# A change to a kernel

A Trainium2 kernel in raw Bass. Each change is traced through the code before it is run; then its result is given, and at the end why.

## The inputs

The reference program's inputs, by name, type and shape:

~~~text
x: float32 [4, 64, 128, 128]
L0_conv_fg_w1: float32 [16, 64]
L0_conv_fg_w2: float32 [64, 16]
L0_conv_q_w: float32 [64, 64]
L0_conv_q_b: float32 [64]
L0_conv_sr1_w: float32 [64, 64, 8, 8]
L0_conv_sr1_b: float32 [64]
L0_conv_ln1_g: float32 [64]
L0_conv_ln1_b: float32 [64]
L0_conv_kv1_w: float32 [64, 128]
L0_conv_kv1_b: float32 [128]
L0_conv_sr2_w: float32 [64, 64, 16, 16]
L0_conv_sr2_b: float32 [64]
L0_conv_ln2_g: float32 [64]
L0_conv_ln2_b: float32 [64]
L0_conv_kv2_w: float32 [64, 128]
L0_conv_kv2_b: float32 [128]
L0_conv_dw_w: float32 [64, 1, 3, 3]
L0_conv_proj_w: float32 [64, 64]
L0_conv_proj_b: float32 [64]
L1_conv_gn1_w: float32 [64]
L1_conv_gn1_b: float32 [64]
L1_conv_afno_w1: float32 [2, 4, 16, 16]
L1_conv_afno_b1: float32 [2, 4, 16]
L1_conv_afno_w2: float32 [2, 4, 16, 16]
L1_conv_afno_b2: float32 [2, 4, 16]
L1_conv_gn2_w: float32 [64]
L1_conv_gn2_b: float32 [64]
L1_conv_fe_w: float32 [64, 64]
L1_conv_fe_b: float32 [64]
L1_conv_g1_w: float32 [128, 64]
L1_conv_g1_b: float32 [128]
L1_conv_bn1_g: float32 [128]
L1_conv_bn1_b: float32 [128]
L1_conv_bn1_rm: float32 [128]
L1_conv_bn1_rv: float32 [128]
L1_conv_ca_w1: float32 [8, 128]
L1_conv_ca_b1: float32 [8]
L1_conv_ca_w2: float32 [128, 8]
L1_conv_ca_b2: float32 [128]
L1_conv_g2_w: float32 [64, 128]
L1_conv_g2_b: float32 [64]
L1_conv_bn2_g: float32 [64]
L1_conv_bn2_b: float32 [64]
L1_conv_bn2_rm: float32 [64]
L1_conv_bn2_rv: float32 [64]
L1_conv_g3_w: float32 [16, 64]
L1_conv_g3_b: float32 [16]
L1_conv_shared_w: float32 [2, 64, 64]
L1_conv_shared_b: float32 [2, 64]
L1_conv_expert_w: float32 [16, 64, 64]
L1_conv_expert_b: float32 [16, 64]
L2_conv_w1: float32 [64, 64, 20, 20]
L3_conv_spa_in_w: float32 [256, 64]
L3_conv_spa_conv_w: float32 [128, 1, 4]
L3_conv_spa_conv_b: float32 [128]
L3_conv_spa_xproj_w: float32 [36, 128]
L3_conv_spa_dt_w: float32 [128, 4]
L3_conv_spa_dt_b: float32 [128]
L3_conv_spa_A_log: float32 [128, 16]
L3_conv_spa_D: float32 [128]
L3_conv_spa_out_w: float32 [64, 128]
L3_conv_spe_in_w: float32 [32, 8]
L3_conv_spe_conv_w: float32 [16, 1, 4]
L3_conv_spe_conv_b: float32 [16]
L3_conv_spe_xproj_w: float32 [33, 16]
L3_conv_spe_dt_w: float32 [16, 1]
L3_conv_spe_dt_b: float32 [16]
L3_conv_spe_A_log: float32 [16, 16]
L3_conv_spe_D: float32 [16]
L3_conv_spe_out_w: float32 [8, 16]
L3_conv_spa_gn_w: float32 [64]
L3_conv_spa_gn_b: float32 [64]
L3_conv_spe_gn_w: float32 [64]
L3_conv_spe_gn_b: float32 [64]
L3_conv_att_w: float32 [2]
~~~

## The kernel

This version passes the check below. Parts that the changes do not touch are left out, as marked.

~~~python
import math
from contextlib import ExitStack
import numpy as np
import concourse.bass as bass
from concourse import mybir
F32 = mybir.dt.float32
BF16 = mybir.dt.bfloat16
ALU = mybir.AluOpType
ACT = mybir.ActivationFunctionType
AX = mybir.AxisListType
B, C, H, W = 4, 64, 128, 128
WF = W // 2 + 1
HW = H * W
# ... lines 14 to 16 left out
class Stage:
# ... lines 18 to 24 left out
        for sem in self.numbers:
# ... lines 26 to 28 left out
    def sb(self, name, shape, dt=F32):
        return self.ctx.enter_context(self.nc.sbuf_tensor(f"{self.name}_{name}", shape, dt))
    def ps(self, name, shape, dt=F32):
        return self.ctx.enter_context(self.nc.psum_tensor(f"{self.name}_{name}", shape, dt))
    def sem(self, name):
        sem = self.sems.enter_context(self.nc.semaphore(f"{self.name}_{name}"))
        self.numbers.append(sem)
        return sem
# ... lines 37 to 40 left out
def turns(eng, n):
    def run(body):
        body(0)
        if n > 1:
            with eng.Fori(1, n) as j:
                body(j)
# ... lines 47 to 83 left out
        (rows_done, rows_copied, spec_done, spec_copied, squared, summed, rooted) = (
            st.sem(n) for n in ("rows_done", "rows_copied", "spec_done", "spec_copied", "squared", "summed", "rooted"))
# ... lines 86 to 324 left out
NH, HD = 4, 16
# ... lines 326 to 330 left out
def keys_and_values(nc, xs, ident, ln, wk, bk, part_rows, wv, dwv, k_out, v_out):
    PC, NCH = 80, 4
    with Stage(nc, "kv") as st:
# ... lines 334 to 427 left out
            def link(ins):
                seen[0] += 1
                ins.then_inc(step, 1)
                dve.wait_ge(step, seen[0])
# ... lines 432 to 480 left out
        def _(act):
# ... lines 482 to 489 left out
            for n in range(4 * NH):
                act.wait_ge(k_done, n + 1)
                for m, (u, v) in enumerate(((0, NK1), (NK1, NK))):
                    nc.scalar.activation(kf[:, n, u:v], p_k[n % 2][:, u:v], ACT.Identity,
                                         bias=bks[:, m, n % NH:n % NH + 1]).then_inc(k_ready, 1)
# ... lines 495 to 498 left out
def patches_and_queries(nc, xf, w1, w2, bias, wq, bq, ident, xs, qp):
    HALF, QC, NQ, NX, NP, START = HW // 2, 512, B * HW // 1024, 8, 4, 44
# ... lines 501 to 503 left out
    with Stage(nc, "patch") as st:
        xr = st.sb("x", [128, B * HALF])
        wb = st.sb("wb", [128, 3, 32, C])
# ... lines 507 to 518 left out
        w_used, summed, copied, ready, xs_stored = (st.sem(n) for n in ("w_used", "summed", "copied", "ready", "xs_stored"))
# ... lines 520 to 633 left out
def attention(nc, x, qp, kd, vdr, ident, wp, bp, den, x1, st1):
    QC, T = 512, 4
# ... lines 636 to 639 left out
    HEAD = 2
    NV = 10
    GROUPS = (range(0, 4), range(4, 8), range(8, 10))
# ... lines 643 to 664 left out
    with Stage(nc, "attention") as st:
# ... lines 666 to 773 left out
        def _(pe):
# ... lines 775 to 806 left out
            def product(c, g):
                last = GROUPS[g][-1]
# ... lines 809 to 862 left out
        def _(act):
# ... lines 864 to 874 left out
            def copy_out(c):
# ... lines 876 to 1042 left out
def fourier_mlp(nc, low, st1, gmat, gwb, sign, w1, w2, bias, modes, gn_out):
    K2 = MD * MD
    with Stage(nc, "mlp") as st:
# ... lines 1046 to 1091 left out
        def _(dve):
            seen = [0]
            def link(ins):
                seen[0] += 1
                ins.then_inc(step, 1)
                dve.wait_ge(step, seen[0])
# ... lines 1098 to 1100 left out
            for b in range(B):
                last = nc.vector.bn_aggr(mv[:, b, :], stt[:, b].rearrange("p m s -> p (m s)"))
# ... lines 1103 to 1120 left out
            for b in range(B):
                last = nc.vector.tensor_scalar(xs[:, b, :], xs[:, b, :], ab[:, 0, b:b + 1], None, ALU.mult)
# ... lines 1123 to 1146 left out
        def _(act):
# ... lines 1148 to 1155 left out
            for j in range(NCK // 2):
                for s in range(2):
                    act.wait_ge(o_done[s], j + 1)
                    dst = os[:, j, :, 16 * s:16 * s + 16].rearrange("p k m -> p m k")
                    nc.scalar.activation(dst, p_o[s][:, :].rearrange("p (m k) -> p m k", m=16), ACT.Identity,
                                         bias=bs[:, 1:2]).then_inc(o_ready[s], 1)
# ... lines 1162 to 1249 left out
def second_residual(nc, x1, y, gn1, hr, st2):
    xv = x1.rearrange("(a p) c h w -> (p c) a (h w)", a=2)
    yv = y.rearrange("(a p c) h w -> (p c) a (h w)", a=2, p=2)
    with Stage(nc, "resid") as st:
# ... lines 1254 to 1278 left out
        def _(act):
            act.wait_ge(a1_ready, 1)
            for a in range(2):
                @turns(act, NCK1 // 2)
                def _(j):
                    for s in range(2):
                        act.wait_ge(x_in[s], 16 * (a * NCK1 // 2) + 16 * j + 16)
                        act.wait_ge(added[s], a * NCK1 // 2 + j)
                        nc.scalar.activation(ts[:, s, :], xs[:, s, :], ACT.Identity, scale=a1[:, a:a + 1],
                                             bias=ab[:, 1, a:a + 1]).then_inc(scaled[s], 1)
# ... lines 1289 to 1312 left out
def features(nc, hr, st2, gmat, gwb, fe_w, fe_b, feats, mean_out):
    NF = HW // 512
    with Stage(nc, "feats") as st:
# ... lines 1316 to 1357 left out
        def _(dve):
            seen = [0]
            def link(ins):
                seen[0] += 1
                ins.then_inc(step, 1)
                dve.wait_ge(step, seen[0])
            for a in range(2):
                last = nc.vector.bn_aggr(mv[:, a, :], st2[:, a].rearrange("p m s -> p (m s)"))
# ... lines 1366 to 1418 left out
NE, TOP, NSH = 16, 4, 2
NX = NSH + TOP
def routing(nc, mean, g1w, bn1, ca1, ca1b, ca2, ca2b, g2w, bn2, g3w, g3b, before, sel_out, wts_out):
    with Stage(nc, "route") as st:
# ... lines 1423 to 1444 left out
        hot = st.sb("hot", [B, TOP, NE])
# ... lines 1446 to 1469 left out
        def _(dve):
            seen = [0]
            def link(ins):
                seen[0] += 1
                ins.then_inc(step, 1)
                dve.wait_ge(step, seen[0])
# ... lines 1476 to 1497 left out
            for k in range(TOP):
                nc.vector.tensor_scalar(hot[:, k, :], rank[:, :], float(k), None, ALU.is_equal).then_inc(hot_ready, 1)
# ... lines 1500 to 1522 left out
        def _(act):
# ... lines 1524 to 1528 left out
            nc.scalar.activation(h1[:, :], p[0][:, 0:B], ACT.Gelu, scale=s1[:, 0:1], bias=s1[:, 1:2]).then_inc(active, 1)
            act.wait_ge(product, 2)
            nc.scalar.activation(ca[:, :], p[1][0:8, 0:B], ACT.Gelu, bias=c1b[:, 0:1]).then_inc(active, 1)
            act.wait_ge(product, 3)
            nc.scalar.activation(sg[:, :], p[2][:, 0:B], ACT.Sigmoid, scale=2.0, bias=c2b[:, 0:1]).then_inc(active, 1)
            act.wait_ge(product, 4)
            nc.scalar.activation(h2[:, :], p[3][0:64, 0:B], ACT.Gelu, scale=s2[:, 0:1], bias=s2[:, 1:2]).then_inc(active, 1)
            act.wait_ge(ready, 2)
            nc.scalar.activation(ex[:, :], val[:, :], ACT.Exp, scale=0.5, bias=nb[:, 0:1]).then_inc(raised, 1)
def experts(nc, hr, feats, sel, wts, we, be, ws, bs, out1):
# ... lines 1539 to 1541 left out
    with Stage(nc, "experts") as st:
        wes = st.sb("wes", [128, C, NE])
        bes = st.sb("bes", [128, NE])
        hot = st.sb("hot", [128, 2, TOP, NE])
# ... lines 1546 to 1548 left out
        bx = st.sb("bx", [128, 2, NX])
# ... lines 1550 to 1555 left out
        summed = [st.sem(f"summed{k}") for k in range(NX)]
# ... lines 1557 to 1564 left out
        def _(sp):
            for dst, src in ((wes[:, :, :], we), (bes[:, :], be)):
                sp.dma_start(dst, src).then_inc(loaded, 16)
            for a in range(2):
                sp.dma_start(wx[:, a, 0:NSH, :], ws).then_inc(loaded, 16)
                sp.dma_start(bx[:, a, 0:NSH], bs).then_inc(loaded, 16)
# ... lines 1571 to 1579 left out
            def store(a, j, s):
                sp.wait_ge(summed[NX - 1], a * N * 2 + 2 * j + s + 1)
# ... lines 1582 to 1598 left out
        def _(act):
            act.wait_ge(w_ready, 1)
            for a in range(2):
                @turns(act, N)
                def _(j):
                    for s in range(2):
                        n = a * N * 2 + 2 * j + s
                        for k in range(NX):
                            act.wait_ge(x_done, n * NX + k + 1)
                            nc.scalar.activation(p_x[k][:, :], p_x[k][:, :], ACT.Gelu, bias=bx[:, a, k:k + 1]).then_inc(x_ready, 1)
        @block.tensor
        def _(pe):
            pe.wait_ge(w_ready, 1)
            for a in range(2):
                @turns(pe, N)
                def _(j):
                    for s in range(2):
                        n = a * N * 2 + 2 * j + s
                        pe.wait_ge(f_in[s], 16 * (a * N + j) + 16)
                        for k in range(NX):
                            pe.wait_ge(summed[k], n)
# ... lines 1620 to 1622 left out
        def _(dve):
            seen = [0]
            def link(ins):
                seen[0] += 1
                ins.then_inc(step, 1)
                dve.wait_ge(step, seen[0])
            dve.wait_ge(loaded, 16 * 14)
            dve.wait_ge(zeroed, 2)
            for a in range(2):
                for k in range(TOP):
                    link(nc.vector.tensor_tensor(pk[:, :, :], wes[:, :, :], hot[:, a, k, :].unsqueeze(1).broadcast_to([128, C, NE]), ALU.mult))
                    for q in range(2):
                        r = slice(64 * q, 64 * q + 64)
                        last = nc.vector.tensor_reduce(wx[r, a, NSH + k, 64 * q:64 * q + 64], pk[r], AX.X, ALU.add)
# ... lines 1637 to 1640 left out
            for a in range(2):
                last = nc.vector.tensor_reduce(bx[:, a, NSH:NX], pb[:, a], AX.X, ALU.add)
                if a == 0:
                    link(last)
            last.then_inc(w_ready, 1)
            for a in range(2):
                @turns(dve, N)
                def _(j):
                    for s in range(2):
                        n = a * N * 2 + 2 * j + s
                        dve.wait_ge(stored[s], 16 * (a * N + j))
                        for k in range(NX):
                            dve.wait_ge(x_ready, n * NX + k + 1)
                            if k:
                                dve.wait_ge(summed[k - 1], n + 1)
                            part = os[:, s, :] if k else hr[:, a, bass.ds((2 * j + s) * 512, 512)]
                            nc.vector.scalar_tensor_tensor(os[:, s, :], p_x[k][:, :], gx[:, a, k:k + 1], part,
                                                           ALU.mult, ALU.add).then_inc(summed[k], 1)
M2 = 20
KEPT = 69
PADX = 36
def hartley_modes(nc, low, t_re, t_im, half, wm, mixc, modes, x2):
    M3 = M2 + 1
    with Stage(nc, "modes2") as st:
# ... lines 1665 to 1714 left out
            def link(ins):
                seen[0] += 1
                ins.then_inc(step, 1)
                dve.wait_ge(step, seen[0])
# ... lines 1719 to 1761 left out
        def _(act):
            @turns(act, M2 // 2)
            def _(j):
                for s in range(2):
                    act.wait_ge(o_done[s], j + 1)
                    nc.scalar.activation(o[:, :, :, bass.ds(2 * j + s, 1)].rearrange("p b k m -> p b (k m)"),
                                         p_o[s][:, 0:M2 * B].rearrange("p (k b) -> p b k", b=B), ACT.Copy).then_inc(o_copied[s], 1)
LX = B * H * KEPT
FULL = KEPT - 4
ST = 16
TK, CG, DE = 8, 8, 16
TD = TK * DE
def after(eng, sem, n):
    if not (isinstance(n, int) and n <= 0):
        eng.wait_ge(sem, n)
RA = 7
NA = RA * KEPT
NF = RA * FULL
NCA = -(-B * H // RA)
LXP = NCA * NA
JUMP = 36
SHIFT = KEPT - JUMP - 1
STEADY = W // 2 - 4
def stream(eng, n, unroll, head, tail, *parts):
    def fixed(i):
        for lag, part in parts:
            c = i - lag
            if 0 <= c < n:
                part(c, c % unroll, c // unroll)
    for i in range(head):
        fixed(i)
    with eng.Fori(0, (n - head) // unroll - 1) as j:
        for s in range(unroll):
            for lag, part in parts:
                c = head + s - lag
                part(j * unroll + c, c % unroll, j + c // unroll)
    for i in range(n - unroll, n + tail):
        fixed(i)
def spatial_mamba(nc, x2, w_in, w_conv, w_z, conv_b, w_xd, w_dt, dt_b, w_brep, w_crep, w_b, a_log, a_log2, skip_d, w_out, one_hot, fold, ident,
                  steady, ys, xf2):
    NC, UA, HEAD, NBL, NP = NCA, 4, 10, 16, 8
    OWN = 3
    FED = [j for j in range(NP) if j != OWN]
    ND = len(FED)
    with Stage(nc, "spa") as st:
# ... lines 1807 to 1812 left out
        wd = st.sb("wd", [128, 128])
        db = st.sb("db", [128, 2])
        wbr = st.sb("wbr", [128, 128])
        wcr = st.sb("wcr", [128, 128])
        wb = st.sb("wb", [128, ST])
        av = st.sb("av", [128, ST])
        av2 = st.sb("av2", [128, NBL])
# ... lines 1820 to 1822 left out
        hot = st.sb("hot", [128, 4, 128])
        fd = st.sb("fd", [128, 4, 32])
        idt = st.sb("idt", [128, 128])
        c0 = st.sb("c0", [128, 8])
        xrep = st.sb("xrep", [128, 128])
        a0 = st.sb("a0", [128, ST])
        b0 = st.sb("b0", [128, ST])
        jump = st.sb("jump", [128, ST])
        jump2 = st.sb("jump2", [128, NBL])
        xt = st.sb("xt", [128, UA, NA + 4])
        fold60 = st.sb("fold60", [128, RA])
        sg = st.sb("sg", [128, 2, NA])
        xz = st.sb("xz", [128, UA, 2, NA])
        soft = st.sb("soft", [128, NA])
        relu = st.sb("relu", [128, NA])
# ... lines 1838 to 1845 stand in the diff
        uc = st.sb("uc", [128, 2, NA])
        y2 = st.sb("y2", [128, NA])
# ... lines 1848 to 1854 stand in the diff
        (loaded, step, setup_act, setup_pe, w_ready, zeroed, jump_ready, jump_out, jump_in) = (
            st.sem(n) for n in ("loaded", "step", "setup_act", "setup_pe", "w_ready", "zeroed", "jump_ready", "jump_out", "jump_in"))
        (dt_done, x_done, z_done, b_done, c_done, x_read, z_read, soft_step, soft_ready, b_copied, c_copied) = (
            st.sem(n) for n in ("dt_done", "x_done", "z_done", "b_done", "c_done", "x_read", "z_read", "soft_step", "soft_ready",
# ... lines 1859 to 1866 stand in the diff
        def rows(t):
            return t.rearrange("p (r w) -> p r w", w=KEPT)
        def full(t):
            return rows(t)[:, :, 0:FULL]
        def jumps(t):
# ... lines 1872 to 1877 stand in the diff
        def _(sp):
            def load(c, s):
                for q in range(2):
                    sp.dma_start(xt[q * C:(q + 1) * C, s, 0:NA + 3], x2[:, bass.ds(c * NA + (PADX - SHIFT - 3 - q), NA + 3)]).then_inc(x_in[s], 16)
            def next_load(c, s, r):
                if isinstance(c, int) and c + UA >= NC:
                    return
                sp.wait_ge(z_done, c + 1)
                load(c + UA, s)
            def spread_own(c, s, r):
                sp.wait_ge(u_ready, c + 1)
                for e in range(2):
                    i = 32 * (2 * (OWN % 2) + e) + 8 * (OWN // 2)
                    sp.dma_start(uc[:, e, :], du[i:i + 8, s % 2, 1, :].unsqueeze(1).broadcast_to([8, ST, NA])).then_inc(u_in, 16)
            def store(c, s, r):
                sp.wait_ge(out_copied, c + 1)
# ... lines 1894 to 1897 left out
            for dst, src in ((wi[:, :, :], w_in), (wc[:, :, :], w_conv), (wz[:, :], w_z), (cb[:, 0:1], conv_b), (wxd[:, :], w_xd),
                             (wdt[:, :], w_dt), (db[:, 0:1], dt_b), (wbr[:, :], w_brep), (wcr[:, :], w_crep), (wb[:, :], w_b), (av[:, :], a_log),
                             (av2[:, :], a_log2), (dd[:, :], skip_d), (wo[:, :], w_out), (hot[:, :, :], one_hot), (fd[:, :, :], fold),
                             (idt[:, :], ident)):
                sp.dma_start(dst, src).then_inc(loaded, 16)
            for s in range(UA):
                load(s, s)
            sp.wait_ge(jump_ready, 1)
            sp.dma_start(steady.rearrange("(d s) -> d s", s=ST), jump[:, :]).then_inc(jump_out, 16)
# ... lines 1907 to 1910 left out
            stream(sp, NC, UA, HEAD, 4, (0, keep_x), (0, next_load), (1, spread_own), (3, store))
            for s in range(2):
                sp.wait_ge(stored[s], 16 * (NC // 2))
            for s in range(UA):
                sp.wait_ge(x_kept[s], 16 * ((NC + UA - 1 - s) // UA))
        @block.gpsimd
        def _(pool):
            nc.gpsimd.memset(fold60[:, :], float(STEADY)).then_inc(zeroed, 1)
            pool.wait_ge(zeroed, 1)
            nc.gpsimd.memset(hs[:, :, 0:SHIFT], 0.0).then_inc(zeroed, 1)
# ... lines 1921 to 1924 left out
            def step_sizes(c, s, r):
                pool.wait_ge(soft_ready, c + 1)
                after(pool, dt_spread, (c - 1) * NP)
                after(pool, u_spread, (c - 1) * ND)
                after(pool, u_in, (c - 1) * 32)
                d, e = du[:, s % 2, 0, :], du[:, s % 2, 1, :]
                nc.gpsimd.tensor_tensor(d, soft[:, :], relu[:, :], ALU.add).then_inc(dt_step, 1)
                pool.wait_ge(dt_step, 2 * c + 1)
                pool.wait_ge(activated, c + 1)
                after(pool, bx_pool, c)
                nc.gpsimd.tensor_tensor(e, d, xz[:, s, 0, :], ALU.mult).then_inc(u_ready, 1)
                pool.wait_ge(u_ready, c + 1)
                nc.gpsimd.tensor_tensor(jumps(d), jumps(d), fold60[:, :], ALU.mult).then_inc(dt_step, 1)
            def weigh(j0, j1):
                def run(c, s, r):
# ... lines 1940 to 1964 stand in the diff
                after(pe, soft_step, 3 * c - 1)
                nc.tensor.matmul(p_x[:, 0:NA], wi[:, 0, :], xt[:, s, 3:3 + NA], start=True, stop=False)
                nc.tensor.matmul(p_x[:, 0:NA], wi[:, 1, :], xt[:, s, 1:1 + NA], start=False, stop=True).then_inc(x_done, 1)
            def project_z(c, s, r):
                pe.wait_ge(x_kept[s], 16 * r + 16)
                pe.wait_ge(x_read, 2 * c + 2)
                nc.tensor.matmul(p_x[:, 0:NA], wz[:, :], xt[0:C, s, 3:3 + NA], start=True, stop=True).then_inc(z_done, 1)
            def derive_dt(c, s, r):
                pe.wait_ge(activated, c + 1)
                after(pe, c_copied, c)
                nc.tensor.matmul(p_x[:, 0:NA], wd[:, :], xz[:, s, 0, :], start=True, stop=True).then_inc(dt_done, 1)
            def derive_b(c, s, r):
                if isinstance(c, int):
                    pe.wait_ge(z_read, 2 * min(c + 2, NC))
                else:
                    pe.wait_ge(z_read, 2 * c + 4)
                pe.wait_ge(soft_step, 3 * c + 2)
                nc.tensor.matmul(p_x[:, 0:NA], wbr[:, :], xz[:, s, 0, :], start=True, stop=True).then_inc(b_done, 1)
            def derive_c(c, s, r):
                pe.wait_ge(b_copied, c + 1)
                nc.tensor.matmul(p_x[:, 0:NA], wcr[:, :], xz[:, s, 0, :], start=True, stop=True).then_inc(c_done, 1)
# ... lines 1986 to 1996 stand in the diff
                def run(c, s, r):
                    pe.wait_ge(u_ready, c + 1)
                    after(pe, bx_ready, c * ND + FED.index(j))
                    for e in range(2):
                        g = 2 * (j % 2) + e
                        v = slice(32 * g, 32 * g + 32)
                        mm = nc.tensor.matmul(p_u[:, e, 0:NA], hot[v, j // 2, :], du[v, s % 2, 1, :], start=True, stop=True)
                    mm.then_inc(u_spread, 1)
                return run
            def skip(c, s, r):
                after(pe, out_copied, c)
                nc.tensor.matmul(p_y[:, 0:NA], dg[:, :], xz[:, s, 0, :], start=True, stop=False)
            def total(q):
                def run(c, s, r):
                    pe.wait_ge(weighted, c * NP + (2 * q + 2))
                    for g in range(4):
                        mm = nc.tensor.matmul(p_y[32 * g:32 * g + 32, 0:NA], fd[:, q, :], hc[:, (4 * q + g) % 8, :], start=False, stop=(q == 3))
                    mm.then_inc(summed, 1)
                return run
            def project_out(c, s, r):
                pe.wait_ge(y_ready, c + 1)
                nc.tensor.matmul(p_y[0:C, 0:NA], wo[:, :], y2[:, :], start=True, stop=True).then_inc(out_done, 1)
            stream(pe, NC, UA, HEAD, 4,
# ... lines 2020 to 2028 left out
        def _(act):
# ... lines 2030 to 2032 left out
            def link(ins):
                seen[0] += 1
                ins.then_inc(setup_act, 1)
                act.wait_ge(setup_act, seen[0])
            link(nc.scalar.activation(av[:, :], av[:, :], ACT.Exp))
            act.wait_ge(step, 1)
            link(nc.scalar.activation(c0[:, 2:3], cb[:, 1:2], ACT.Exp))
# ... lines 2040 to 2047 stand in the diff
            link(nc.scalar.activation(a0[:, :], av[:, :], ACT.Exp, scale=c0[:, 6:7]))
            link(nc.scalar.activation(av2[:, :], av2[:, :], ACT.Exp))
            act.wait_ge(w_ready, 1)
            def read_x(c, s, r):
                act.wait_ge(x_done, c + 1)
                after(act, activated, c)
                after(act, y_ready, c - UA + 1)
                after(act, summed, 4 * (c - UA + 1))
                nc.scalar.activation(xz[:, s, 0, :], p_x[:, 0:NA], ACT.Identity, bias=cb[:, 0:1]).then_inc(x_read, 1)
                nc.scalar.activation(sg[:, 0, :], p_x[:, 0:NA], ACT.Exp, scale=-1.0, bias=cb[:, 1:2]).then_inc(x_read, 1)
            def read_z(c, s, r):
                act.wait_ge(z_done, c + 1)
                nc.scalar.activation(xz[:, s, 1, :], p_x[:, 0:NA], ACT.Copy).then_inc(z_read, 1)
                nc.scalar.activation(sg[:, 1, :], p_x[:, 0:NA], ACT.Exp, scale=-1.0).then_inc(z_read, 1)
            def sigmoid_ln(c, s, r):
                act.wait_ge(x_read, 2 * c + 2)
                act.wait_ge(z_read, 2 * c + 2)
                nc.scalar.activation(sg[:, :, :], sg[:, :, :], ACT.Ln, bias=1.0).then_inc(sig_step, 1)
            def sigmoid_exp(c, s, r):
                act.wait_ge(sig_step, c + 1)
                nc.scalar.activation(sg[:, :, :], sg[:, :, :], ACT.Exp, scale=-1.0).then_inc(sig_ready, 1)
            def softplus_in(c, s, r):
                act.wait_ge(dt_done, c + 1)
                after(act, dt_step, 2 * c - 1)
                nc.scalar.activation(soft[:, :], p_x[:, 0:NA], ACT.Abs, bias=db[:, 0:1]).then_inc(soft_step, 1)
                nc.scalar.activation(relu[:, :], p_x[:, 0:NA], ACT.Relu, bias=db[:, 0:1]).then_inc(soft_step, 1)
            def softplus_out(c, s, r):
                act.wait_ge(soft_step, 3 * c + 2)
                nc.scalar.activation(soft[:, :], soft[:, :], ACT.Exp, scale=-1.0).then_inc(soft_step, 1)
                act.wait_ge(soft_step, 3 * c + 3)
                nc.scalar.activation(soft[:, :], soft[:, :], ACT.Ln, bias=1.0).then_inc(soft_ready, 1)
            def copy_b(c, s, r):
                act.wait_ge(b_done, c + 1)
                after(act, bx_ready, ND * (c - 1))
                after(act, bx_pool, c - 1)
                nc.scalar.activation(br[:, s % 2, :], p_x[:, 0:NA], ACT.Copy).then_inc(b_copied, 1)
            def copy_c(c, s, r):
                act.wait_ge(c_done, c + 1)
                after(act, weighted, NP * (c - 1))
                nc.scalar.activation(cr2[:, s % 2, :], p_x[:, 0:NA], ACT.Copy).then_inc(c_copied, 1)
            def decay(j0, j1):
# ... lines 2089 to 2095 stand in the diff
                if isinstance(c, int):
                    after(act, stored[s % 2], 16 * (c // 2))
# ... lines 2098 to 2105 stand in the diff
            seen = [0]
            def link(ins):
                seen[0] += 1
                ins.then_inc(step, 1)
                dve.wait_ge(step, seen[0])
            dve.wait_ge(loaded, LOADS)
            link(nc.vector.tensor_scalar(cb[:, 1:2], cb[:, 0:1], -1.0, None, ALU.mult))
            dve.wait_ge(setup_act, 4)
            link(nc.vector.tensor_tensor(c0[:, 0:2], cb[:, 0:1].broadcast_to([128, 2]), c0[:, 2:3].broadcast_to([128, 2]), ALU.mult))
            link(nc.vector.tensor_copy(xrep[:, :], c0[:, 0:1].broadcast_to([128, 128])))
            dve.wait_ge(setup_pe, 1)
            link(nc.vector.tensor_copy(wd[:, :], p_d[0][:, 0:128]))
            link(nc.vector.tensor_scalar(av[:, :], av[:, :], -1.0, None, ALU.mult))
            dve.wait_ge(setup_act, 7)
# ... lines 2120 to 2126 stand in the diff
                e = slice(a * ST // 2, (a + 1) * ST // 2)
                wide = [128, ST // 2, STEADY]
                link(nc.vector.tensor_copy(a60[:, a], a0[:, e].unsqueeze(2).broadcast_to(wide)))
                link(nc.vector.tensor_copy(b60[:, a], b0[:, e].unsqueeze(2).broadcast_to(wide)))
                link(nc.vector.memset(a60[:, a, :, 0:1], 0.0))
                link(nc.vector.tensor_tensor_scan(b60[:, a].rearrange("p s n -> p (s n)"), a60[:, a].rearrange("p s n -> p (s n)"),
                                                  b60[:, a].rearrange("p s n -> p (s n)"), 0.0, ALU.mult, ALU.add))
                link(nc.vector.tensor_copy(jump[:, e], b60[:, a, :, STEADY - 1]))
# ... lines 2135 to 2142 stand in the diff
            def feed(j):
                def run(c, s, r):
# ... lines 2145 to 2167 stand in the diff
                after(dve, out_done, c)
                nc.vector.tensor_tensor(y2[:, :], p_y[:, 0:NA], xz[:, s, 1, :], ALU.mult).then_inc(y_ready, 1)
            order = []
            for j in range(NP):
                if j + 1 == NP:
                    order.append((1, feed(0)))
                elif j + 1 != OWN:
# ... lines 2175 to 2178 left out
            stream(dve, NC, UA, HEAD, 4, *order)
GP, SUB = 512, 128
NSUB = GP // SUB
LF = B * H * FULL
def spectral_mamba(nc, x2, w_in, w_conv, w_xd, w_dt, w_bc, dt_b, skip_d, a_wide, a_mask, w_out, ident, ye):
    NC, UE, HEAD = LF // GP, 4, 9
    HALF = DE // 2 * ST * TK
    DV = DE - 2
    with Stage(nc, "spe") as st:
# ... lines 2188 to 2193 left out
        db = st.sb("db", [TD, 1])
# ... lines 2195 to 2208 left out
        bx = st.sb("bx", [128, 2, DE, ST, TK])
        hs = st.sb("hs", [128, 2, DE, ST, TK])
        hc = st.sb("hc", [128, NSUB, ST, DE, TK])
        y2 = st.sb("y2", [TD, GP])
        res = st.sb("res", [C, 2, GP])
        p_pre = st.ps("p_pre", [128, GP])
        p_y = st.ps("p_y", [128, GP])
        p_bc = [st.ps(f"p_bc{s}", [128, 512]) for s in range(2)]
        p_d = [st.ps(f"p_d{h}", [128, HALF]) for h in range(2)]
# ... lines 2218 to 2222 left out
        (bc_done, cu_copied, bx_ready, bx_pool, summed, y_ready, out_done, out_copied) = (
            st.sem(n) for n in ("bc_done", "cu_copied", "bx_ready", "bx_pool", "summed", "y_ready", "out_done", "out_copied"))
        dta_done, decayed, scanned, weighted = st.sem2("dta_done"), st.sem2("decayed"), st.sem2("scanned"), st.sem2("weighted")
        block = st.block()
        def steps(k, d):
            n = d.stop - d.start
            return bcu[:, k, 2, d.start * TK:d.stop * TK].rearrange("p (d t) -> p d t", t=TK).unsqueeze(2).broadcast_to([128, n, ST, TK])
        def rows_for(v, d):
            return v.rearrange("p (s t) -> p s t", t=TK).unsqueeze(1).broadcast_to([128, d.stop - d.start, ST, TK])
        @block.sync
        def _(sp):
            def load(c, s):
                sp.dma_start(xt[0:64, s, :], x2[:, bass.ds(c * GP, GP)]).then_inc(x_in[s], 16)
            def next_load(c, s, r):
                if isinstance(c, int) and c + UE >= NC:
# ... lines 2238 to 2240 left out
            def store(c, s, r):
                sp.wait_ge(out_copied, c + 1)
                sp.dma_start(ye[:, bass.ds(c * GP, GP)], res[:, s % 2, :]).then_inc(stored[s % 2], 16)
            for dst, src in ((wi[:, :], w_in), (wc[:, :], w_conv), (wxd[:, :], w_xd), (wdt[:, :], w_dt), (wbc[:, :], w_bc),
                             (db[:, :], dt_b), (dd[:, :], skip_d), (wa[:, :], a_wide), (am[:, :], a_mask), (wo[:, :], w_out), (idt[:, :], ident)):
# ... lines 2246 to 2249 left out
            for s in range(2):
                sp.wait_ge(stored[s], 16 * ((NC + 1 - s) // 2))
        @block.gpsimd
        def _(pool):
# ... lines 2254 to 2271 left out
            def weigh(k, h):
                def run(c, s, r):
                    pool.wait_ge(scanned[h], NSUB * c + (k + 1))
                    pool.wait_ge(cu_copied, NSUB * c + (k + 1))
                    after(pool, summed, NSUB * c + (k - 3))
                    d = slice(h * DE // 2, (h + 1) * DE // 2)
                    rows = rows_for(bcu[:, k, 1, :], d)
                    nc.gpsimd.tensor_tensor(hc[:, k, :, d, :].rearrange("p s d t -> p d s t"), hs[:, k % 2, d, :, :], rows, ALU.mult)\
                        .then_inc(weighted[h], 1)
                return run
            def feed(k):
                def run(c, s, r):
                    pool.wait_ge(cu_copied, NSUB * c + (k + 1))
                    after(pool, scanned[1], NSUB * c + (k - 1))
                    d = slice(DV, DE)
                    nc.gpsimd.tensor_tensor(bx[:, k % 2, d], steps(k, d), rows_for(bcu[:, k, 0, :], d), ALU.mult).then_inc(bx_pool, 1)
# ... lines 2288 to 2292 left out
        def _(pe):
# ... lines 2294 to 2304 left out
            def project_out(c, s, r):
                pe.wait_ge(y_ready, c + 1)
                pe.wait_ge(z_read, 2 * min(c + 4, NC) if isinstance(c, int) else 2 * c + 8)
                after(pe, out_copied, c)
                nc.tensor.matmul(p_pre[0:C, :], wo[:, :], y2[:, :], start=True, stop=True).then_inc(out_done, 1)
# ... lines 2310 to 2314 left out
            def b_c_u(k):
                def run(c, s, r):
                    pe.wait_ge(u_ready, c + 1)
                    after(pe, bx_ready, NSUB * c + (k - 1))
                    after(pe, cu_copied, NSUB * c + (k - 1))
                    px = slice(SUB * k, SUB * k + SUB)
                    nc.tensor.matmul(p_bc[k % 2][:, 0:2 * TD], xz[:, s, 0, px], wbc[:, :], start=True, stop=True)
                    nc.tensor.matmul(p_bc[k % 2][:, 2 * TD:3 * TD], u[:, s % 2, px], idt[:, :], start=True, stop=True).then_inc(bc_done, 1)
                return run
            def dt_a(k, h):
                def run(c, s, r):
                    pe.wait_ge(dt_ready, c + 1)
                    after(pe, scanned[h], NSUB * c + k)
                    for q in range(2):
                        e = slice(32 * (2 * h + q), 32 * (2 * h + q) + 32)
                        mm = nc.tensor.matmul(p_d[h][:, 512 * q:512 * q + 512], dt[e, s % 2, SUB * k:SUB * k + SUB], wa[e, :], start=True, stop=True)
                    mm.then_inc(dta_done[h], 1)
# ... lines 2332 to 2336 left out
            def total(k):
                def run(c, s, r):
                    for h in range(2):
                        pe.wait_ge(weighted[h], NSUB * c + (k + 1))
                    px = slice(SUB * k, SUB * k + SUB)
                    for n in range(ST):
                        mm = nc.tensor.matmul(p_y[:, px], hc[:, k, n].rearrange("p d t -> p (d t)"), idt[:, :], start=False, stop=(k == NSUB - 1 and n == ST - 1))
                    mm.then_inc(summed, 1)
# ... lines 2345 to 2351 left out
        def _(act):
            act.wait_ge(loaded, 16 * 11)
            act.preload_act_table_set("natural_log_exp_and_others")
            nc.scalar.activation(wa[:, :], wa[:, :], ACT.Exp).then_inc(wa_exp, 1)
            act.wait_ge(w_ready, 4)
            def read_x(c, s, r):
# ... lines 2358 to 2360 left out
                nc.scalar.activation(xz[:, s, 0, :], p_pre[:, :], ACT.Copy).then_inc(x_read, 1)
                nc.scalar.activation(sg[:, 0, :], p_pre[:, :], ACT.Exp, scale=-1.0).then_inc(x_read, 1)
            def sigmoid_x(c, s, r):
                act.wait_ge(x_read, 2 * c + 2)
                nc.scalar.activation(sg[:, 0, :], sg[:, 0, :], ACT.Ln, bias=1.0).then_inc(x_step, 1)
                act.wait_ge(x_step, c + 1)
                nc.scalar.activation(sg[:, 0, :], sg[:, 0, :], ACT.Exp, scale=-1.0).then_inc(x_sig, 1)
            def read_z(c, s, r):
                act.wait_ge(z_done, c + 1)
                after(act, z_active, c)
                nc.scalar.activation(xz[:, s, 1, :], p_pre[:, :], ACT.Copy).then_inc(z_read, 1)
                nc.scalar.activation(sg[:, 1, :], p_pre[:, :], ACT.Exp, scale=-1.0).then_inc(z_read, 1)
            def sigmoid_z(c, s, r):
                act.wait_ge(z_read, 2 * c + 2)
                nc.scalar.activation(sg[:, 1, :], sg[:, 1, :], ACT.Ln, bias=1.0).then_inc(z_step, 1)
                act.wait_ge(z_step, c + 1)
                nc.scalar.activation(sg[:, 1, :], sg[:, 1, :], ACT.Exp, scale=-1.0).then_inc(z_sig, 1)
            def softplus(c, s, r):
                act.wait_ge(dt_done, c + 1)
                after(act, dt_ready, c)
                nc.scalar.activation(soft[:, :], p_pre[:, :], ACT.Abs, bias=db[:, 0:1]).then_inc(soft_step, 1)
                nc.scalar.activation(relu[:, :], p_pre[:, :], ACT.Relu, bias=db[:, 0:1]).then_inc(soft_step, 1)
                act.wait_ge(soft_step, 3 * c + 2)
                nc.scalar.activation(soft[:, :], soft[:, :], ACT.Exp, scale=-1.0).then_inc(soft_step, 1)
                act.wait_ge(soft_step, 3 * c + 3)
                nc.scalar.activation(soft[:, :], soft[:, :], ACT.Ln, bias=1.0).then_inc(soft_ready, 1)
            def copy_c_u(k):
                def run(c, s, r):
                    act.wait_ge(bc_done, NSUB * c + (k + 1))
                    after(act, bx_ready, NSUB * c + (k - 3))
                    after(act, bx_pool, NSUB * c + (k - 3))
                    after(act, weighted[0], NSUB * c + (k - 3))
                    after(act, weighted[1], NSUB * c + (k - 3))
                    nc.scalar.activation(bcu[:, k].rearrange("p q n -> p (q n)"), p_bc[k % 2][:, 0:3 * TD], ACT.Copy).then_inc(cu_copied, 1)
                return run
            def decay(k, h):
                def run(c, s, r):
                    act.wait_ge(dta_done[h], NSUB * c + (k + 1))
                    v = p_d[h][:, :].rearrange("p (n t) -> p n t", t=TK)[:, :, 1:]
                    nc.scalar.activation(v, v, ACT.Exp).then_inc(decayed[h], 1)
                return run
            def copy_out(c, s, r):
                act.wait_ge(out_done, c + 1)
# ... lines 2404 to 2407 left out
                nc.scalar.activation(res[:, s % 2, :], p_pre[0:C, :], ACT.Copy).then_inc(out_copied, 1)
# ... lines 2409 to 2414 left out
        def _(dve):
# ... lines 2416 to 2423 left out
            def feed(k):
                def run(c, s, r):
                    dve.wait_ge(cu_copied, NSUB * c + (k + 1))
                    after(dve, scanned[0], NSUB * c + (k - 1))
                    after(dve, scanned[1], NSUB * c + (k - 1))
                    d = slice(0, DV)
                    nc.vector.tensor_tensor(bx[:, k % 2, d], steps(k, d), rows_for(p_bc[k % 2][:, 0:TD], d), ALU.mult).then_inc(bx_ready, 1)
                return run
            def scan(k, h):
                def run(c, s, r):
                    dve.wait_ge(decayed[h], NSUB * c + (k + 1))
                    dve.wait_ge(bx_ready, NSUB * c + (k + 1))
                    if h == 1:
                        dve.wait_ge(bx_pool, NSUB * c + (k + 1))
                    after(dve, weighted[h], NSUB * c + (k - 1))
                    d = slice(h * DE // 2, (h + 1) * DE // 2)
                    nc.vector.tensor_tensor_scan(hs[:, k % 2, d].rearrange("p d s t -> p (d s t)"), p_d[h][:, :],
                                                 bx[:, k % 2, d].rearrange("p d s t -> p (d s t)"), 0.0, ALU.mult, ALU.add).then_inc(scanned[h], 1)
                return run
            def gate(c, s, r):
                dve.wait_ge(summed, NSUB * c + NSUB)
                dve.wait_ge(z_active, c + 1)
                after(dve, out_done, c)
                nc.vector.tensor_tensor(y2[:, :], p_y[:, :], xz[:, s, 1, :], ALU.mult).then_inc(y_ready, 1)
# ... lines 2448 to 2452 left out
def merge_branches(nc, ys, ye, x2, gmat, gwb, att, out):
# ... lines 2454 to 2457 left out
    with Stage(nc, "merge") as st:
# ... lines 2459 to 2509 left out
        def _(act):
            act.wait_ge(max_ready, 1)
            nc.scalar.activation(at[:, 3:5], at[:, 0:2], ACT.Exp, bias=at[:, 2:3]).then_inc(raised, 1)
# ... lines 2513 to 2517 left out
            for a in range(2):
                @turns(act, NS)
                def _(j):
                    for s in range(2):
                        act.wait_ge(merged[s], a * NS + j)
                        for q, t in enumerate((t1, t2)):
                            nc.scalar.activation(t[:, s, :], v[q][:, a, bass.ds((2 * j + s) * N, N)], ACT.Silu,
                                                 scale=sh[:, 0, q, a:a + 1], bias=sh[:, 1, q, a:a + 1]).then_inc(silu_ready[s], 1)
                        act.wait_ge(stored[s], 16 * (a * NS) + 16 * j)
                        nc.scalar.activation(os[:, s, :, L:W - LR], zv[:, a:a + 1].unsqueeze(2).broadcast_to([128, NR, W - LR - L]),
                                             ACT.Copy).then_inc(filled[s], 1)
# ... lines 2529 to 2534 left out
        def _(dve):
            seen = [0]
            def link(ins):
                seen[0] += 1
                ins.then_inc(step, 1)
                dve.wait_ge(step, seen[0])
# ... lines 2541 to 2556 left out
            for i in range(4):
                last = nc.vector.bn_aggr(mv[:, i, :], bs[:, i].rearrange("p m s -> p (m s)"))
# ... lines 2559 to 2720 left out
def shape_constants():
# ... lines 2722 to 2747 left out
    both = np.concatenate([rs.T, cs.T], 0) * keep
    k["c_m2"] = of_two_images(np.concatenate([both[:, :37], both[:, 96:]], 1))
    hot = np.zeros((4, 4, 8, 4, 8, ST))
# ... lines 2751 to 2765 left out
    k["before"] = np.tile(np.tril(np.ones((NE, NE)), -1), (B, 1, 1))
# ... lines 2767 to 2783 left out
def build(nc, t, out):
# ... lines 2785 to 2798 left out
    with nc.sbuf_tensor("hr", [128, 2, HW], F32) as hr:
        with nc.sbuf_tensor("st2", [128, 2, 32, 6], F32) as st2:
# ... lines 2801 to 2823 left out
~~~

## The check

Each version is built for the chip and then run in the instruction-level simulator with its race detector on. The run must end, and the outputs must be finite and agree with the reference within bounds. A version can fail by a data race, a semaphore race, a deadlock, NaN or inf, wrong values, a read of memory that it has not written, or a refusal by the build. The simulator fills memory that was never written with NaN and refuses most reads of bytes that still belong to an earlier tile.

## Change 1, to the kernel above

~~~diff
--- before.py
+++ after.py
@@ -1838,8 +1838,8 @@
         du = st.sb("du", [128, 2, 2, NA])
         br = st.sb("br", [128, 2, NA])
         cr2 = st.sb("cr2", [128, 2, NA])
-        bx = st.sb("bx", [128, NBL, NA])
-        hs = st.sb("hs", [128, NBL, NA])
+        bx = st.sb("bx", [128, NBL, NA + 1])
+        hs = st.sb("hs", [128, NBL, NA + 1])
         hc = st.sb("hc", [128, 8, NA])
         a60 = hc[:, 0:2, 0:ST // 2 * STEADY].rearrange("p a (s n) -> p a s n", n=STEADY)
         b60 = hc[:, 2:4, 0:ST // 2 * STEADY].rearrange("p a (s n) -> p a s n", n=STEADY)
@@ -1848,7 +1848,7 @@
         res = st.sb("res", [C, 2, NA])
         p_x = st.ps("p_x", [128, 512])
         p_y = st.ps("p_y", [128, 512])
-        p_d = [st.ps(f"p_d{i}", [128, 512]) for i in range(4)]
+        p_d = [st.ps(f"p_d{i}", [128, 1024]) for i in range(2)]
         p_u = st.ps("p_u", [128, 2, 512])
         x_in, stored = [st.sem(f"x_in{s}") for s in range(UA)], st.sem2("stored")
         x_kept = [st.sem(f"x_kept{s}") for s in range(UA)]
@@ -1859,8 +1859,8 @@
                                 "b_copied", "c_copied"))
         (sig_step, sig_ready, activated, dt_step, u_ready, u_in, bx_pool) = (
             st.sem(n) for n in ("sig_step", "sig_ready", "activated", "dt_step", "u_ready", "u_in", "bx_pool"))
-        (dt_spread, u_spread, decay_ready, bx_ready, scanned, weighted, summed, y_ready, out_done, out_copied) = (
-            st.sem(n) for n in ("dt_spread", "u_spread", "decay_ready", "bx_ready", "scanned", "weighted", "summed", "y_ready",
+        (dt_spread, u_spread, decay_ready, bx_ready, scanned, carried, weighted, summed, y_ready, out_done, out_copied) = (
+            st.sem(n) for n in ("dt_spread", "u_spread", "decay_ready", "bx_ready", "scanned", "carried", "weighted", "summed", "y_ready",
                                 "out_done", "out_copied"))
         LOADS = 16 * 17
         block = st.block()
@@ -1872,6 +1872,11 @@
             return rows(t)[:, :, KEPT - 1]
         def kept(t):
             return t.rearrange("p k (r w) -> p k r w", w=KEPT)[:, :, :, 0:KEPT - 1]
+        def block_of(j, e):
+            o = 512 if e else 511 - NA
+            return p_d[j % 2][:, o:o + NA]
+        def joined(t, j):
+            return t[:, 2 * j:2 * j + 2, :].rearrange("p e n -> p (e n)")[:, 0:2 * NA + 1]
         def b_kept(s):
             return rows(br[:, s % 2, :])[:, :, 0:KEPT - 1].unsqueeze(1).broadcast_to([128, 2, RA, KEPT - 1])
         @block.sync
@@ -1940,25 +1945,25 @@
                     if j0 == 0:
                         pool.wait_ge(c_copied, c + 1)
                     for j in range(j0, j1):
-                        pool.wait_ge(scanned, c * NBL + (2 * j + 2))
+                        pool.wait_ge(scanned, c * NP + (j + 1))
                         after(pool, summed, c * 4 + (j // 2 - 1))
                         k = 2 * j
-                        nc.gpsimd.tensor_tensor(hc[:, k % 8:k % 8 + 2, :], hs[:, k:k + 2, :],
+                        nc.gpsimd.tensor_tensor(hc[:, k % 8:k % 8 + 2, :], hs[:, k:k + 2, 0:NA],
                                                 cr2[:, s % 2, :].unsqueeze(1).broadcast_to([128, 2, NA]), ALU.mult).then_inc(weighted, 1)
                 return run
             def own_feed(c, s, r):
                 pool.wait_ge(b_copied, c + 1)
                 pool.wait_ge(u_in, 32 * c + 32)
-                after(pool, scanned, (c - 1) * NBL + (2 * OWN + 2))
-                nc.gpsimd.tensor_tensor(kept(bx[:, 2 * OWN:2 * OWN + 2, :]), b_kept(s), kept(uc[:, :, :]), ALU.mult).then_inc(bx_pool, 1)
+                after(pool, scanned, (c - 1) * NP + (OWN + 1))
+                nc.gpsimd.tensor_tensor(kept(bx[:, 2 * OWN:2 * OWN + 2, 0:NA]), b_kept(s), kept(uc[:, :, :]), ALU.mult).then_inc(bx_pool, 1)
             stream(pool, NC, UA, HEAD, 2, (2, own_feed), (2, weigh(0, 1)), (1, step_sizes), (2, weigh(1, 6)), (0, silu), (2, weigh(6, 8)))
         @block.tensor
         def _(pe):
             pe.wait_ge(loaded, LOADS)
             nc.tensor.matmul(p_d[0][:, 0:128], wxd[:, :], wdt[:, :], start=True, stop=True).then_inc(setup_pe, 1)
             pe.wait_ge(step, 4)
-            nc.tensor.matmul(p_d[1][:, 0:2], wd[:, :], c0[:, 0:2], start=True, stop=True).then_inc(setup_pe, 1)
-            nc.tensor.matmul(p_d[2][:, 0:ST], xrep[:, :], wb[:, :], start=True, stop=True).then_inc(setup_pe, 1)
+            nc.tensor.matmul(p_d[0][:, 512:514], wd[:, :], c0[:, 0:2], start=True, stop=True).then_inc(setup_pe, 1)
+            nc.tensor.matmul(p_d[1][:, 0:ST], xrep[:, :], wb[:, :], start=True, stop=True).then_inc(setup_pe, 1)
             pe.wait_ge(w_ready, 1)
             def project_x(c, s, r):
                 pe.wait_ge(x_in[s], 32 * r + 32)
@@ -1986,11 +1991,11 @@
             def spread_dt(j):
                 def run(c, s, r):
                     pe.wait_ge(dt_step, 2 * c + 2)
-                    after(pe, scanned, c * NBL + (2 * j - 2))
+                    after(pe, scanned, c * NP + (j - 1))
                     for e in range(2):
                         g = 2 * (j % 2) + e
                         v = slice(32 * g, 32 * g + 32)
-                        mm = nc.tensor.matmul(p_d[(2 * j + e) % 4][:, 0:NA], hot[v, j // 2, :], du[v, s % 2, 0, :], start=True, stop=True)
+                        mm = nc.tensor.matmul(block_of(j, e), hot[v, j // 2, :], du[v, s % 2, 0, :], start=True, stop=True)
                     mm.then_inc(dt_spread, 1)
                 return run
             def spread_u(j):
@@ -2040,8 +2045,8 @@
             link(nc.scalar.activation(c0[:, 2:3], c0[:, 2:3], ACT.Ln, bias=1.0))
             link(nc.scalar.activation(c0[:, 2:3], c0[:, 2:3], ACT.Exp, scale=-1.0))
             act.wait_ge(setup_pe, 2)
-            nc.scalar.activation(c0[:, 4:5], p_d[1][:, 0:1], ACT.Relu, bias=db[:, 0:1])
-            link(nc.scalar.activation(c0[:, 5:6], p_d[1][:, 0:1], ACT.Abs, bias=db[:, 0:1]))
+            nc.scalar.activation(c0[:, 4:5], p_d[0][:, 512:513], ACT.Relu, bias=db[:, 0:1])
+            link(nc.scalar.activation(c0[:, 5:6], p_d[0][:, 512:513], ACT.Abs, bias=db[:, 0:1]))
             link(nc.scalar.activation(c0[:, 5:6], c0[:, 5:6], ACT.Exp, scale=-1.0))
             link(nc.scalar.activation(c0[:, 5:6], c0[:, 5:6], ACT.Ln, bias=1.0))
             act.wait_ge(step, 6)
@@ -2089,7 +2094,7 @@
                 def run(c, s, r):
                     for k in range(2 * j0, 2 * j1):
                         act.wait_ge(dt_spread, c * NP + (k // 2 + 1))
-                        nc.scalar.activation(p_d[k % 4][:, 0:NA], p_d[k % 4][:, 0:NA], ACT.Exp, scale=av2[:, k:k + 1]).then_inc(decay_ready, 1)
+                        nc.scalar.activation(block_of(k // 2, k % 2), block_of(k // 2, k % 2), ACT.Exp, scale=av2[:, k:k + 1]).then_inc(decay_ready, 1)
                 return run
             def copy_out(c, s, r):
                 act.wait_ge(out_done, c + 1)
@@ -2098,8 +2103,14 @@
                 else:
                     act.wait_ge(stored[s % 2], 32 * r + 16 * (s // 2))
                 nc.scalar.activation(res[:, s % 2, :], p_y[0:C, 0:NA], ACT.Copy).then_inc(out_copied, 1)
-            stream(act, NC, UA, HEAD, 4, (2, decay(0, 1)), (1, softplus_in), (2, decay(1, 2)), (1, softplus_out), (2, decay(2, 3)), (0, read_x),
-                   (2, decay(3, 4)), (3, copy_out), (0, read_z), (2, decay(4, 5)), (0, sigmoid_ln), (2, decay(5, 6)), (1, copy_b),
+            def carry(h):
+                def run(c, s, r):
+                    act.wait_ge(scanned, c * NP + 4 * (h + 1))
+                    k = 8 * h
+                    nc.scalar.activation(bx[:, k:k + 8:2, NA:NA + 1], hs[:, k + 1:k + 8:2, NA - 1:NA], ACT.Copy).then_inc(carried, 1)
+                return run
+            stream(act, NC, UA, HEAD, 4, (2, decay(0, 1)), (1, softplus_in), (2, decay(1, 2)), (3, carry(1)), (1, softplus_out), (2, decay(2, 3)), (0, read_x),
+                   (2, decay(3, 4)), (3, copy_out), (0, read_z), (2, decay(4, 5)), (0, sigmoid_ln), (2, decay(5, 6)), (2, carry(0)), (1, copy_b),
                    (0, sigmoid_exp), (2, decay(6, 7)), (1, copy_c), (2, decay(7, 8)))
         @block.vector
         def _(dve):
@@ -2120,7 +2131,7 @@
             link(nc.vector.tensor_tensor(c0[:, 6:7], c0[:, 4:5], c0[:, 5:6], ALU.add))
             link(nc.vector.tensor_tensor(c0[:, 7:8], c0[:, 6:7], c0[:, 0:1], ALU.mult))
             dve.wait_ge(setup_pe, 3)
-            link(nc.vector.tensor_scalar(b0[:, :], p_d[2][:, 0:ST], c0[:, 7:8], None, ALU.mult))
+            link(nc.vector.tensor_scalar(b0[:, :], p_d[1][:, 0:ST], c0[:, 7:8], None, ALU.mult))
             dve.wait_ge(setup_act, 9)
             link(nc.vector.tensor_scalar(av2[:, :], av2[:, :], -1.0, None, ALU.mult))
             for a in range(2):
@@ -2135,8 +2146,10 @@
             dve.sem_inc(jump_ready, 1)
             link(nc.vector.tensor_tensor(wi[:, :, :], wi[:, :, :], wc[:, :, :], ALU.mult))
             link(nc.vector.tensor_scalar(dg[:, :], idt[:, :], dd[:, 0:1], None, ALU.mult))
+            for i in range(2):
+                link(nc.vector.memset(p_d[i][:, 511:512], 0.0))
             dve.wait_ge(jump_in, 64)
-            nc.vector.tensor_copy(bx[:, :, :].rearrange("p k (r w) -> p k r w", w=KEPT)[:, :, :, KEPT - 1],
+            nc.vector.tensor_copy(bx[:, :, 0:NA].rearrange("p k (r w) -> p k r w", w=KEPT)[:, :, :, KEPT - 1],
                                   jump2[:, :].unsqueeze(2).broadcast_to([128, NBL, RA])).then_inc(w_ready, 1)
             dve.wait_ge(w_ready, 1)
             dve.wait_ge(zeroed, 2)
@@ -2145,23 +2158,27 @@
                     if j == 0:
                         dve.wait_ge(b_copied, c + 1)
                     dve.wait_ge(u_spread, c * ND + (FED.index(j) + 1))
-                    after(dve, scanned, (c - 1) * NBL + (2 * j + 2))
-                    nc.vector.tensor_tensor(kept(bx[:, 2 * j:2 * j + 2, :]), b_kept(s), kept(p_u[:, :, 0:NA]), ALU.mult).then_inc(bx_ready, 1)
+                    after(dve, scanned, (c - 1) * NP + (j + 1))
+                    nc.vector.tensor_tensor(kept(bx[:, 2 * j:2 * j + 2, 0:NA]), b_kept(s), kept(p_u[:, :, 0:NA]), ALU.mult).then_inc(bx_ready, 1)
                 return run
             def scan(j):
                 def run(c, s, r):
-                    for k in (2 * j, 2 * j + 1):
-                        dve.wait_ge(decay_ready, c * NBL + (k + 1))
-                        if k % 2 == 0:
-                            if j == OWN:
-                                dve.wait_ge(bx_pool, c + 1)
-                            else:
-                                dve.wait_ge(bx_ready, c * ND + (FED.index(j) + 1))
-                            after(dve, weighted, (c - 1) * NP + (j + 1))
-                        start = isinstance(c, int) and c == 0
-                        v = slice(SHIFT if start else 0, NA)
-                        nc.vector.tensor_tensor_scan(hs[:, k, v], p_d[k % 4][:, v], bx[:, k, v], 0.0 if start else hs[:, k, NA - 1:NA],
-                                                     ALU.mult, ALU.add).then_inc(scanned, 1)
+                    k = 2 * j
+                    dve.wait_ge(decay_ready, c * NBL + (k + 2))
+                    if j == OWN:
+                        dve.wait_ge(bx_pool, c + 1)
+                    else:
+                        dve.wait_ge(bx_ready, c * ND + (FED.index(j) + 1))
+                    after(dve, weighted, (c - 1) * NP + (j + 1))
+                    if isinstance(c, int) and c == 0:
+                        for e in range(2):
+                            last = nc.vector.tensor_tensor_scan(hs[:, k + e, SHIFT:NA], block_of(j, e)[:, SHIFT:NA], bx[:, k + e, SHIFT:NA],
+                                                                0.0, ALU.mult, ALU.add)
+                    else:
+                        dve.wait_ge(carried, 2 * c + (j // 4 - 1))
+                        last = nc.vector.tensor_tensor_scan(joined(hs, j), p_d[j % 2][:, 511 - NA:512 + NA], joined(bx, j), hs[:, k, NA - 1:NA],
+                                                            ALU.mult, ALU.add)
+                    last.then_inc(scanned, 1)
                 return run
             def gate(c, s, r):
                 dve.wait_ge(summed, 4 * c + 4)
~~~

### Trace

1. The hunks in order.
- `bx`, `hs` widen from NA to NA+1 columns. NA = 7·69 = 483, so 484.
- `p_d`: four [128,512] tensors become two [128,1024].
- New semaphore `carried`.
- `block_of(j, e)` and `joined(t, j)` are new views.
- Pool `weigh` and `own_feed`: `scanned` counts move from NBL to NP units, slices become `0:NA`.
- PE setup matmuls move to `p_d[0][:, 512:514]` and `p_d[1][:, 0:ST]`.
- `spread_dt` writes `block_of(j, e)` with a new `scanned` wait.
- ACT setup reads `p_d[0][:, 512:513]`.
- `decay` works on `block_of`.
- New ACT `carry(h)` copies final states from `hs` into `bx` column NA.
- DVE setup: `b0` reads `p_d[1]`, column 511 of each `p_d[i]` is zeroed, the jump copy is sliced.
- `feed` waits are recounted; `scan` issues one joined scan for c > 0.

2. Space. PSUM: `p_x` 1, `p_y` 1, `p_d` 2×2, `p_u` 2 gives 8 banks, as before. SBUF grows by 2·16·4 = 128 bytes per partition; the total cannot be formed because allocations are left out.

3. Layout. `block_of(j,0)` is columns 28..510 (bank 0 of the tensor). `block_of(j,1)` is 512..994 (bank 1). Each matmul output stays within one bank, given a bank-aligned tensor start. The scan reads `511 - NA:512 + NA` = 28..994, 967 elements = 2·NA+1. `joined` gives block k columns 0..482 at positions 0..482, column NA at position 483, and block k+1 at 484..966. Position 483 meets PSUM column 511. With decay 0 there, the state becomes `bx[:, k, NA]`, the carry of block k+1. The alignment holds. The Trainium skill ("Advanced Engine Details and Errata") states that trn2 can read several PSUM banks in one instruction. The scan has one PSUM tensor input, and the `hs` initial value is a pointer scalar.

4. Does column 511 stay zero? The matmuls write 28..510 and 512..994. The Trainium skill ("PSUM — Partial Sum Buffer") says `first_mm` clears bits, not data, so the memset value survives. `decay` never touches 511. It is written before `w_ready`, which PE and ACT wait on.

5. Setup banks. Is `p_d[0]` bank 0 read while PE writes? `wd` is copied from `p_d[0][:, 0:128]` at step 4, and PE waits `step >= 4` before writing columns 512:514 in bank 1. ACT reads that bank after `setup_pe >= 2`, while PE's third matmul goes to `p_d[1]` bank 0. The memsets hit bank 0 of each tensor, after the linked `wd` and `b0` copies. ACT's Relu and Abs reads precede `setup_act >= 7`, which DVE waits for. No overlap remains.

6. `scanned` now counts 8 per chunk, and pair j of chunk c brings it to 8c+j+1. At c = 0 the increment sits on the second of two scans, issued in order on DVE with disjoint outputs.
- `weigh` waits 8c+j+1, its own pair.
- `own_feed` and `feed` wait 8(c−1)+j+1, the previous reader of that `bx` pair.
- `spread_dt(j)` waits 8c+j−1, which is pair j−2, the last user of `p_d[j % 2]`. For c=5, j=0 that is 39, chunk 4 pair 6. For j=1 it is 40, pair 7. The old wait 16c+2j−2 named the same pair, so no stronger dependency appears.
- `scan` waits `decay_ready >= 16c+k+2`, both blocks decayed, so ACT has left both banks before DVE reads.

7. `carried` counts. ACT iteration i runs `carry(1)` for c = i−3, then `carry(0)` for c = i−2. The sequence is carry(0)(0)=1, carry(1)(0)=2, carry(0)(1)=3, so carry(h)(c) gives 2c+h+1. `scan` at c needs carry(j//4)(c−1) = 2c−2+j//4+1 = 2c+j//4−1, which matches the wait. NC = ⌈512/7⌉ = 74; tail 4 reaches i = 77, and lag 3 needs 76. The last carries are issued.

8. Carry slices. For h=0, `bx[:, 0:8:2, NA]` takes `hs[:, 1:8:2, NA-1]`, blocks 1,3,5,7. For h=1, blocks 8..14 take 9..15. Four elements each. The wait `8c + 4(h+1)` covers pairs 4h..4h+3, the writers of those `hs` columns and the readers of the previous carry. The overwrite of `hs` by chunk c+1 waits on `carried`. Both directions close. At c = 0 the scans write SHIFT..482 (SHIFT = 32), which includes column 482. `bx` column NA is first read at c = 1, after the first carry. `hs` column NA is only written.

9. Deadlock through ACT order? `carry(1)(i−3)` needs all scans of chunk i−3. Those need `decay(7,8)` from iteration i−1 and carry(1)(i−4), both earlier. Directly before it, `decay(1,2)(i−2)` already needs `spread_dt(1)`, which waits 8(i−2), the same count. `carry(0)(i−2)` needs pair 3 of chunk i−2. `decay(5,6)` directly before it needs `spread_dt(5)`, which waits 8c+4, again the same count. Neither carry adds a blocking wait. Scans for j<4 at chunk c need carry(0)(c−1), issued one ACT iteration earlier. Scans for j≥4 need carry(1)(c−1), issued in iteration c+2 before `decay(2,3)`, hence before their own decays. The even scan now also needs the odd block's decay, issued directly after on ACT under the same `dt_spread` wait. The PE and DVE stream orders are partly left out.

10. Same-engine hazards on DVE. The joined scan reads `hs[:, k, NA-1:NA]`, written by the previous chunk's scan. `feed(j)` waits on `scanned` for it, and the `carried` wait covers j = OWN through ACT. The scan overwrites that element itself, as the old scan did at its own last position; it is a per-partition scalar operand, and the element is written at position 482 of the stream. `joined(hs, j)` now also writes both blocks at once, guarded by `weighted >= 8(c−1)+j+1`, which covers Pool's read of both.

11. Views. `kept(bx[..., 0:NA])` splits 483 = 7·69 with k stride 484, the same kind of sliced view as `kept(p_u[:, :, 0:NA])`. `joined` merges two contiguous dims of the full width. The Pool memset `hs[:, :, 0:SHIFT]` still covers what `weigh` reads at c = 0; lines 1921 to 1924 are left out. The jump copy addresses column 68 of each row within `0:NA`, unchanged. Matmul outputs at column 28 are fp32 aligned.

12. Values. At position 483 the scan computes 0·state + carry, exact for a finite state. Block k+1 then starts from the same number the old scan took from `hs[:, k+1, NA-1]`.

13. Weighing. No count, bank or slice disagrees. The riskiest new access is the `carry` copy between `hs` and `bx`, closed by `act.wait_ge(scanned, c * NP + 4 * (h + 1))` and `dve.wait_ge(carried, 2 * c + (j // 4 - 1))`. A residual risk is a build refusal of the two-bank scan operand or of the small SBUF growth. The forecast is a pass.

Verdict before the run: it passes the check (chance of passing: 80 in 100).

### Result

The version passed the check. It also gave the right result on a Trainium2 chip.

## Why change 1 passed

A near version failed with a data race:

~~~text
PsumBankConflict: PSUM bank conflict (core 0): PE WRITE(spa_p_d0) and the earlier DVE WRITE(spa_p_d0) both use PSUM bank 2, partitions 0-31, and nothing orders them: the earlier instruction is DVE instruction #2834 and engine PE is only synchronized with DVE instructions through #2833.
Prior Instruction I-29004 : DVE Memset wait:S[spa_zeroed]>=2 out=[dt.float32@spa_p_d0_set+511:[[1024, 128], [1, 1]]] mode=Const constant=0  update:S[spa_step]++1
[cut]
~~~

From that version to this one:

~~~diff
--- before.py
+++ after.py
@@ -2147,4 +2147,6 @@
             link(nc.vector.tensor_tensor(wi[:, :, :], wi[:, :, :], wc[:, :, :], ALU.mult))
             link(nc.vector.tensor_scalar(dg[:, :], idt[:, :], dd[:, 0:1], None, ALU.mult))
+            for i in range(2):
+                link(nc.vector.memset(p_d[i][:, 511:512], 0.0))
             dve.wait_ge(jump_in, 64)
             nc.vector.tensor_copy(bx[:, :, 0:NA].rearrange("p k (r w) -> p k r w", w=KEPT)[:, :, :, KEPT - 1],
@@ -2152,6 +2154,4 @@
             dve.wait_ge(w_ready, 1)
             dve.wait_ge(zeroed, 2)
-            for i in range(2):
-                link(nc.vector.memset(p_d[i][:, 511:512], 0.0))
             def feed(j):
                 def run(c, s, r):
~~~

The weakest place is the zero in column 511 of each `p_d[i]`. That column shares a PSUM bank with `block_of(j, 0)`, columns 28..510, which PE writes in `spread_dt`. The Trainium skill ("PSUM — Partial Sum Buffer") states the deciding rule: two engines in one bank and quadrant collide even at different addresses, so they need a semaphore between them.

Here `link(nc.vector.memset(p_d[i][:, 511:512], 0.0))` completes before the `tensor_copy` that ends in `.then_inc(w_ready, 1)`, and PE passes `pe.wait_ge(w_ready, 1)` before its stream. That chain orders both memsets ahead of every `spread_dt` matmul.

The near version put the memsets after `dve.wait_ge(zeroed, 2)`, behind the `w_ready` increment; they raise only `step`. The message names the memset at `spa_p_d0_set+511`, DVE #2834, and says PE is synchronized only through #2833, likely the `w_ready` copy. The PE write is likely `spread_dt(0)` at c = 0: its `scanned` count is −1, so `after` emits no wait on DVE. Message and skill page agree. The near version on a chip: not run.

The `carry` path also holds: `carry(h)` of chunk c brings `carried` to 2c+h+1; for chunk c−1 and h = j // 4 that is 2c + j // 4 − 1, which matches the scan's wait `2 * c + (j // 4 - 1)`.

The trace in hindsight. The forecast was right. Step 4 decided it: the memset is "written before `w_ready`, which PE and ACT wait on", though it argued for the value and did not name the shared bank with `spread_dt`. Step 13 ranked `carry` riskiest; the fault shown lay at the memset.

The result settles the doubts of step 13: the build accepted the two-bank scan operand and the 128 extra bytes per partition, and the chip gave the right result. Step 3 assumed a bank-aligned `p_d`. Step 9 rested on partly left-out PE and DVE stream orders, step 11 on left-out Pool setup lines.

To carry over. When a change adds a one-time VectorE write into a PSUM bank that later matmuls write at other columns, check that it completes before the increment that TensorE waits on. Check the first trips in particular, where `after` skips waits whose count is zero or less.
